# A change to a kernel

A Trainium2 kernel in Tile for eight cores. Each change is traced through the code before it is run; then its result is given, and at the end why.

## The inputs

From the reference program:

~~~python
kernel_name = 'mk_adj_resnorm_d2_adj_r2_c70108'
~~~

The reference program's inputs, by name, type and shape, before any split over the cores:

~~~text
x: bfloat16 [16, 512, 128]
adj: bfloat16 [16, 512, 512]
nodemask: bfloat16 [16, 512]
L0_gnn_weight: bfloat16 [256, 128]
L0_gnn_bias: bfloat16 [128]
L1_gnn_weight: bfloat16 [5, 128, 128]
L1_gnn_w_ih: bfloat16 [384, 128]
L1_gnn_w_hh: bfloat16 [384, 128]
L1_gnn_b_ih: bfloat16 [384]
L1_gnn_b_hh: bfloat16 [384]
~~~

## The kernel

This version passes the check below.

~~~python
from concourse import bass, mybir
from concourse.masks import make_identity
BF = mybir.dt.bfloat16
F32 = mybir.dt.float32
OP = mybir.AluOpType
AF = mybir.ActivationFunctionType
NL = 5
def input_shard_spec():
    ax = ("core_a", "core_b", "hbm")
    return {"x": (ax, None, None), "adj": (ax, None, None), "nodemask": (ax, None)}
def kernel(tc, ins, outs):
    nc = tc.nc
    out = outs[0]
    with (
        tc.sbuf_pool(name="sb", bufs=1) as sb,
        tc.psum_pool(name="ps", bufs=1) as ps,
    ):
        def S(shape, dt, name):
            return sb.tile(shape, dt, name=name, tag=name)
        def PS(shape, dt, bank):
            return ps.tile(shape, dt, name=bank, tag=bank)
        ident = S([128, 128], BF, "ident")
        make_identity(nc, ident[:])
        eps_t = S([128, 1], F32, "eps")
        mhalf = S([128, 4], F32, "mhalf")
        nc.gpsimd.memset(mhalf[:], -0.5)
        xn, adj = [], []
        for g in range(2):
            t = S([128, 4, 128], BF, f"xn{g}")
            nc.scalar.dma_start(out=t[:], in_=ins["x"][g].rearrange("(p k) d -> p k d", k=4))
            xn.append(t)
        for g in range(2):
            t = S([128, 4, 512], BF, f"adj{g}")
            nc.sync.dma_start(out=t[:], in_=ins["adj"][g].rearrange("(p k) j -> p k j", k=4))
            adj.append(t)
        w0 = S([128, 2, 128], BF, "w0")
        nc.scalar.dma_start(out=w0[:], in_=ins["L0_gnn_weight"][:, :].rearrange("(t f) o -> f t o", t=2))
        wih = S([128, 3, 128], BF, "wih")
        nc.scalar.dma_start(out=wih[:], in_=ins["L1_gnn_w_ih"][:, :].rearrange("(g c) d -> c g d", g=3))
        whh = S([128, 3, 128], BF, "whh")
        nc.scalar.dma_start(out=whh[:], in_=ins["L1_gnn_w_hh"][:, :].rearrange("(g c) d -> c g d", g=3))
        wl = S([128, NL, 128], BF, "wl")
        nc.sync.dma_start(out=wl[:], in_=ins["L1_gnn_weight"][:, :, :].rearrange("l d e -> d l e"))
        b0 = S([128, 128], BF, "b0")
        nc.gpsimd.dma_start(out=b0[:], in_=ins["L0_gnn_bias"][:].rearrange("(a o) -> a o", a=1).to_broadcast([128, 128]))
        bi = S([128, 3], BF, "bi")
        nc.gpsimd.dma_start(out=bi[:], in_=ins["L1_gnn_b_ih"][:].rearrange("(g c) -> c g", g=3), allow_slow_non_contiguous=True)
        bh = S([128, 3], BF, "bh")
        nc.gpsimd.dma_start(out=bh[:], in_=ins["L1_gnn_b_hh"][:].rearrange("(g c) -> c g", g=3), allow_slow_non_contiguous=True)
        nm = S([128, 2, 4], BF, "nm")
        nc.gpsimd.dma_start(out=nm[:], in_=ins["nodemask"][:, :].rearrange("g (p k) -> p g k", k=4))
        brz = S([128, 2], F32, "brz")
        nc.vector.tensor_tensor(brz[:], bi[:, 0:2], bh[:, 0:2], OP.add)
        bin_ = S([128, 1], F32, "bin")
        nc.vector.tensor_copy(bin_[:], bi[:, 2:3])
        bhn = S([128, 1], F32, "bhn")
        nc.vector.tensor_copy(bhn[:], bh[:, 2:3])
        nmf = S([128, 2, 4], F32, "nmf")
        nc.vector.tensor_copy(nmf[:], nm[:])
        def w_prep():
            wT = []
            for i, w in enumerate((wih, whh)):
                p = PS([128, 3, 128], BF, f"g1b{2 + i}")
                for c in range(3):
                    nc.tensor.transpose(p[:, c, :], w[:, c, :], ident[:])
                t = S([128, 3, 128], BF, f"wT{i}")
                nc.scalar.copy(t[:], p[:])
                wT.append(t)
            return wT
        def layernorm(y, dst, g, tag):
            st = S([128, 4, 6], F32, f"st{tag}{g}")
            mv = S([128, 4, 2], F32, f"mv{tag}{g}")
            for k in range(4):
                nc.vector.bn_stats(st[:, k, :], y[:, k, :])
            for k in range(4):
                nc.vector.bn_aggr(mv[:, k, :], st[:, k, :])
            ve = S([128, 4], F32, f"ve{tag}{g}")
            nc.vector.tensor_scalar(ve[:], mv[:, :, 1], 1e-5, None, OP.add)
            rstd = S([128, 4], F32, f"rstd{tag}{g}")
            nc.gpsimd.tensor_tensor(rstd[:], ve[:], mhalf[:], OP.pow)
            for k in range(4):
                nc.vector.tensor_scalar(dst[:, k, :], y[:, k, :], mv[:, k, 0:1], rstd[:, k:k + 1],
                                        OP.subtract, OP.mult)
        x1n, hT, A = [None, None], [None, None], [None, None]
        def layer0(g):
            px = PS([128, 4, 128], BF, f"g{g}b3")
            for k in range(4):
                nc.tensor.transpose(px[:, k, :], xn[g][:, k, :], ident[:])
            xT = S([128, 4, 128], BF, f"xT{g}")
            nc.scalar.copy(xT[:], px[:])
            xw1 = S([128, 4, 129], BF, f"xw1{g}")
            nc.gpsimd.memset(xw1[:, :, 128:129], 1.0)
            Qb = S([128, 4, 128], F32, f"Qb{g}")
            for h in range(2):
                pq = PS([128, 2, 2, 128], F32, f"g{g}b{h}")
                for k in range(2):
                    nc.tensor.matmul(pq[:, k], xT[:, 2 * h + k, :], w0[:], start=True, stop=True)
                nc.scalar.copy(xw1[:, 2 * h:2 * h + 2, 0:128], pq[:, :, 1, :])
                nc.vector.tensor_tensor(Qb[:, 2 * h:2 * h + 2, :], pq[:, :, 0, :],
                                        b0[:].unsqueeze(1).to_broadcast([128, 2, 128]), OP.add)
            At = S([128, 4, 512], BF, f"A{g}")
            nc.vector.tensor_scalar(At[:], adj[g][:], 0.0, None, OP.not_equal)
            A[g] = At
            adjv = adj[g][:].rearrange("p r (q c) -> p r c q", c=4)
            adjT = S([128, 4, 512], BF, f"adjT{g}")
            for c in range(4):
                pa = PS([128, 4, 128], BF, f"g{g}b{2 + c % 2}")
                for r in range(4):
                    nc.tensor.transpose(pa[:, r, :], adjv[:, r, c, :], ident[:])
                dst = adjT[:, c, :].rearrange("p (r q) -> p r q", r=4)
                if c % 2 == 0:
                    nc.scalar.copy(dst, pa[:])
                else:
                    nc.vector.tensor_copy(dst, pa[:])
            rs = S([128, 4], F32, f"rs{g}")
            pre = S([128, 4, 128], F32, f"pre{g}")
            y = S([128, 4, 128], F32, f"y{g}")
            for h in range(2):
                pp = PS([128, 2, 129], F32, f"g{g}b{h}")
                for k in range(2):
                    for c in range(4):
                        nc.tensor.matmul(pp[:, k, :], adjT[:, c, (2 * h + k) * 128:(2 * h + k + 1) * 128],
                                         xw1[:, c, :], start=(c == 0), stop=(c == 3))
                nc.vector.tensor_scalar(rs[:, 2 * h:2 * h + 2], pp[:, :, 128], 1e-8, None, OP.add)
                nc.vector.reciprocal(rs[:, 2 * h:2 * h + 2], rs[:, 2 * h:2 * h + 2])
                for k in range(2):
                    b = 2 * h + k
                    nc.vector.scalar_tensor_tensor(pre[:, b, :], pp[:, k, 0:128], rs[:, b:b + 1], Qb[:, b, :],
                                                   OP.mult, OP.add)
            nc.vector.scalar_tensor_tensor(y[:], pre[:], 0.0, xn[g][:], OP.max, OP.add)
            x1 = S([128, 4, 128], BF, f"x1{g}")
            layernorm(y, x1, g, "a")
            x1n[g] = x1
            ph = PS([128, 4, 128], BF, f"g{g}b3")
            for k in range(4):
                nc.tensor.transpose(ph[:, k, :], x1[:, k, :], ident[:])
            h0 = S([128, 512], BF, f"hT{g}_0")
            nc.scalar.copy(h0[:].rearrange("p (k q) -> p k q", k=4), ph[:])
            hT[g] = h0
        def gru(g, l):
            h = hT[g]
            pm = PS([128, 4, 128], F32, f"g{g}b3")
            for k in range(4):
                nc.tensor.matmul(pm[:, k, :], h[:, k * 128:(k + 1) * 128], wl[:, l, :], start=True, stop=True)
            m = S([128, 4, 128], BF, f"m{g}")
            nc.scalar.copy(m[:], pm[:])
            pr = PS([128, 512], F32, f"g{g}b0")
            pz = PS([128, 512], F32, f"g{g}b1")
            pn = PS([128, 512], F32, f"g{g}b2")
            nc.tensor.matmul(pr[:], wT[1][:, 0, :], h[:], start=True, stop=False)
            nc.tensor.matmul(pz[:], wT[1][:, 1, :], h[:], start=True, stop=False)
            nc.tensor.matmul(pn[:], wT[1][:, 2, :], h[:], start=True, stop=True)
            hnb = S([128, 512], BF, f"hnb{g}")
            nc.scalar.activation(hnb[:], pn[:], AF.Identity, bias=bhn[:])
            pg = PS([128, 4, 128], F32, f"g{g}b3")
            Av = A[g][:].rearrange("p r (q c) -> p r c q", c=4)
            for k in range(4):
                nc.tensor.matmul(pg[:], m[:, k, :], Av[:, k], start=(k == 0), stop=(k == 3))
            ag = S([128, 512], BF, f"ag{g}")
            nc.vector.tensor_copy(ag[:].rearrange("p (k q) -> p k q", k=4), pg[:])
            nc.tensor.matmul(pr[:], wT[0][:, 0, :], ag[:], start=False, stop=True)
            pi = PS([128, 512], F32, f"g{g}b3")
            nc.tensor.matmul(pi[:], wT[0][:, 2, :], ag[:], start=True, stop=True)
            nc.tensor.matmul(pz[:], wT[0][:, 1, :], ag[:], start=False, stop=True)
            r = S([128, 512], BF, f"r{g}")
            nc.scalar.activation(r[:], pr[:], AF.Sigmoid, bias=brz[:, 0:1])
            t = S([128, 512], BF, f"t{g}")
            nc.vector.tensor_tensor(t[:], r[:], hnb[:], OP.mult)
            u = S([128, 512], F32, f"u{g}")
            nc.vector.tensor_tensor(u[:], pi[:], t[:], OP.add)
            z = S([128, 512], BF, f"z{g}")
            nc.scalar.activation(z[:], pz[:], AF.Sigmoid, bias=brz[:, 1:2])
            n = S([128, 512], BF, f"n{g}")
            nc.scalar.activation(n[:], u[:], AF.Tanh, bias=bin_[:])
            omz = S([128, 512], BF, f"omz{g}")
            nc.vector.tensor_scalar(omz[:], z[:], -1.0, 1.0, OP.mult, OP.add)
            zh = S([128, 512], BF, f"zh{g}")
            nc.gpsimd.tensor_tensor(zh[:], z[:], h[:], OP.mult)
            e = S([128, 512], BF, f"e{g}")
            nc.vector.tensor_tensor(e[:], n[:], omz[:], OP.mult)
            h2 = S([128, 512], BF, f"hT{g}_{(l + 1) % 2}")
            nc.vector.tensor_tensor(h2[:], e[:], zh[:], OP.add)
            hT[g] = h2
        mine = S([128, 2, 4, 128], BF, "mine")
        every = S([128, 8, 2, 4, 128], BF, "every")
        def final(g):
            ph = PS([128, 4, 128], BF, f"g{g}b3")
            h = hT[g]
            for k in range(4):
                nc.tensor.transpose(ph[:, k, :], h[:, k * 128:(k + 1) * 128], ident[:])
            y = S([128, 4, 128], F32, f"y{g}")
            for k in range(4):
                nc.vector.scalar_tensor_tensor(y[:, k, :], ph[:, k, :], nmf[:, g, k:k + 1], x1n[g][:, k, :],
                                               OP.mult, OP.add)
            layernorm(y, mine[:, g], g, "b")
        layer0(0)
        wT = w_prep()
        layer0(1)
        for l in range(NL):
            for g in range(2):
                gru(g, l)
        for g in range(2):
            final(g)
        with tc.collective(replica_groups=[list(range(8))], shared_outs=[every[:]], sems=1) as cc:
            (recv,) = cc.sems
            inc = cc.remote_dma_broadcast_einops(every[:], mine[:], remote_sem=recv, repeat="R p g k d -> S p R g k d")
            cc.wait_inc(recv, inc, acquire=[every[:]])
        ov = out[:, :, :].rearrange("b (p k) d -> p b k d", k=4)
        ev = every[:].rearrange("p r g k d -> p (r g) k d")
        nc.sync.dma_start(out=ov[:, 0:8], in_=ev[:, 0:8])
        nc.scalar.dma_start(out=ov[:, 8:16], in_=ev[:, 8:16])
~~~

## The check

Each version is built for the chip and then run in the instruction-level simulator with its race detector on. The run must end, and the outputs must be finite and agree with the reference within bounds. A version can fail by a data race, a semaphore race, a deadlock, NaN or inf, wrong values, a read of memory that it has not written, or a refusal by the build. The simulator fills memory that was never written with NaN and refuses most reads of bytes that still belong to an earlier tile. Tile gives a tile its slot at its first write; tiles of one tag take their slots in the order in which the code first writes them, while other ready work may be reordered; a deadlock over slots is found when the kernel is built. The race detector takes semaphore waits and drains, with what follows from them, as order. Queue order serves between TensorE's matmuls and transposes, except in the row-tile case below; on another engine it does not order a compute instruction's write after an earlier compute instruction's read, whatever the distance. It also counts as data races, when nothing orders them, two engines on one PSUM bank and 32-partition quadrant, reads included; two matmuls from different row tiles of one tiling mode into one bank and quadrant; and two Pool instructions in which different Q7 cores both read or both write the same 16 partitions, the cores being counted from each operand's start partition. A wait on an engine's compute instruction covers its earlier compute instructions. Most reads of SBUF or PSUM bytes last written under another tensor's name are refused, padding included.

## Change 1, to the kernel above

~~~diff
--- before.py
+++ after.py
@@ -1,5 +1,10 @@
 from concourse import bass, mybir
 from concourse.masks import make_identity
+from concourse.libnrt import (
+    PhysicalAddress,
+    get_dma_mask_from_physical,
+    logical_to_physical_core_id,
+)
 BF = mybir.dt.bfloat16
 F32 = mybir.dt.float32
 OP = mybir.AluOpType
@@ -19,46 +24,53 @@
             return sb.tile(shape, dt, name=name, tag=name)
         def PS(shape, dt, bank):
             return ps.tile(shape, dt, name=bank, tag=bank)
+        xn = [S([128, 4, 128], BF, f"xn{g}") for g in range(2)]
+        adj = [S([128, 4, 512], BF, f"adj{g}") for g in range(2)]
+        w0 = S([128, 2, 128], BF, "w0")
+        wih = S([128, 3, 128], BF, "wih")
+        whh = S([128, 3, 128], BF, "whh")
+        wl = S([128, NL, 128], BF, "wl")
+        b0 = S([128, 128], BF, "b0")
+        bi = S([128, 3], BF, "bi")
+        bh = S([128, 3], BF, "bh")
+        nm = S([128, 2, 4], BF, "nm")
+        def ld_x(e, g):
+            e.dma_start(out=xn[g][:], in_=ins["x"][g].rearrange("(p k) d -> p k d", k=4))
+        def ld_adj(e, g):
+            e.dma_start(out=adj[g][:], in_=ins["adj"][g].rearrange("(p k) j -> p k j", k=4))
+        with tc.manual_schedule(engines={mybir.EngineType.SP}):
+            ld_x(nc.sync, 0)
+            ld_adj(nc.sync, 0)
+            ld_x(nc.sync, 1)
+            ld_adj(nc.sync, 1)
+            nc.sync.dma_start(out=wih[:], in_=ins["L1_gnn_w_ih"][:, :].rearrange("(g c) d -> c g d", g=3))
+            nc.sync.dma_start(out=whh[:], in_=ins["L1_gnn_w_hh"][:, :].rearrange("(g c) d -> c g d", g=3))
+            nc.sync.dma_start(out=wl[:], in_=ins["L1_gnn_weight"][:, :, :].rearrange("l d e -> d l e"))
+        nc.scalar.dma_start(out=w0[:], in_=ins["L0_gnn_weight"][:, :].rearrange("(t f) o -> f t o", t=2))
+        nc.gpsimd.dma_start(out=b0[:], in_=ins["L0_gnn_bias"][:].rearrange("(a o) -> a o", a=1).to_broadcast([128, 128]))
+        nc.gpsimd.dma_start(out=bi[:], in_=ins["L1_gnn_b_ih"][:].rearrange("(g c) -> c g", g=3), allow_slow_non_contiguous=True)
+        nc.gpsimd.dma_start(out=bh[:], in_=ins["L1_gnn_b_hh"][:].rearrange("(g c) -> c g", g=3), allow_slow_non_contiguous=True)
+        nc.gpsimd.dma_start(out=nm[:], in_=ins["nodemask"][:, :].rearrange("g (p k) -> p g k", k=4))
+        warm = S([128, 512], BF, "warm")
+        nc.vector.memset(warm[:], 0.0)
+        wps = PS([128, 512], F32, "g0b2")
+        for _ in range(9):
+            nc.tensor.matmul(wps[:], warm[:, 0:128], warm[:], start=True, stop=True)
         ident = S([128, 128], BF, "ident")
         make_identity(nc, ident[:])
-        eps_t = S([128, 1], F32, "eps")
         mhalf = S([128, 4], F32, "mhalf")
         nc.gpsimd.memset(mhalf[:], -0.5)
-        xn, adj = [], []
-        for g in range(2):
-            t = S([128, 4, 128], BF, f"xn{g}")
-            nc.scalar.dma_start(out=t[:], in_=ins["x"][g].rearrange("(p k) d -> p k d", k=4))
-            xn.append(t)
-        for g in range(2):
-            t = S([128, 4, 512], BF, f"adj{g}")
-            nc.sync.dma_start(out=t[:], in_=ins["adj"][g].rearrange("(p k) j -> p k j", k=4))
-            adj.append(t)
-        w0 = S([128, 2, 128], BF, "w0")
-        nc.scalar.dma_start(out=w0[:], in_=ins["L0_gnn_weight"][:, :].rearrange("(t f) o -> f t o", t=2))
-        wih = S([128, 3, 128], BF, "wih")
-        nc.scalar.dma_start(out=wih[:], in_=ins["L1_gnn_w_ih"][:, :].rearrange("(g c) d -> c g d", g=3))
-        whh = S([128, 3, 128], BF, "whh")
-        nc.scalar.dma_start(out=whh[:], in_=ins["L1_gnn_w_hh"][:, :].rearrange("(g c) d -> c g d", g=3))
-        wl = S([128, NL, 128], BF, "wl")
-        nc.sync.dma_start(out=wl[:], in_=ins["L1_gnn_weight"][:, :, :].rearrange("l d e -> d l e"))
-        b0 = S([128, 128], BF, "b0")
-        nc.gpsimd.dma_start(out=b0[:], in_=ins["L0_gnn_bias"][:].rearrange("(a o) -> a o", a=1).to_broadcast([128, 128]))
-        bi = S([128, 3], BF, "bi")
-        nc.gpsimd.dma_start(out=bi[:], in_=ins["L1_gnn_b_ih"][:].rearrange("(g c) -> c g", g=3), allow_slow_non_contiguous=True)
-        bh = S([128, 3], BF, "bh")
-        nc.gpsimd.dma_start(out=bh[:], in_=ins["L1_gnn_b_hh"][:].rearrange("(g c) -> c g", g=3), allow_slow_non_contiguous=True)
-        nm = S([128, 2, 4], BF, "nm")
-        nc.gpsimd.dma_start(out=nm[:], in_=ins["nodemask"][:, :].rearrange("g (p k) -> p g k", k=4))
         brz = S([128, 2], F32, "brz")
-        nc.vector.tensor_tensor(brz[:], bi[:, 0:2], bh[:, 0:2], OP.add)
         bin_ = S([128, 1], F32, "bin")
-        nc.vector.tensor_copy(bin_[:], bi[:, 2:3])
         bhn = S([128, 1], F32, "bhn")
-        nc.vector.tensor_copy(bhn[:], bh[:, 2:3])
         nmf = S([128, 2, 4], F32, "nmf")
-        nc.vector.tensor_copy(nmf[:], nm[:])
+        def small_prep():
+            nc.vector.tensor_tensor(brz[:], bi[:, 0:2], bh[:, 0:2], OP.add)
+            nc.vector.tensor_copy(bin_[:], bi[:, 2:3])
+            nc.vector.tensor_copy(bhn[:], bh[:, 2:3])
+            nc.vector.tensor_copy(nmf[:], nm[:])
+        wT = []
         def w_prep():
-            wT = []
             for i, w in enumerate((wih, whh)):
                 p = PS([128, 3, 128], BF, f"g1b{2 + i}")
                 for c in range(3):
@@ -66,7 +78,6 @@
                 t = S([128, 3, 128], BF, f"wT{i}")
                 nc.scalar.copy(t[:], p[:])
                 wT.append(t)
-            return wT
         def layernorm(y, dst, g, tag):
             st = S([128, 4, 6], F32, f"st{tag}{g}")
             mv = S([128, 4, 2], F32, f"mv{tag}{g}")
@@ -78,33 +89,36 @@
             nc.vector.tensor_scalar(ve[:], mv[:, :, 1], 1e-5, None, OP.add)
             rstd = S([128, 4], F32, f"rstd{tag}{g}")
             nc.gpsimd.tensor_tensor(rstd[:], ve[:], mhalf[:], OP.pow)
-            for k in range(4):
+            nmr = S([128, 4], F32, f"nmr{tag}{g}")
+            nc.vector.scalar_tensor_tensor(nmr[:], mv[:, :, 0], -1.0, rstd[:], OP.mult, OP.mult)
+            for k in range(2):
                 nc.vector.tensor_scalar(dst[:, k, :], y[:, k, :], mv[:, k, 0:1], rstd[:, k:k + 1],
                                         OP.subtract, OP.mult)
+            nc.gpsimd.tensor_scalar(dst[:, 2, :], y[:, 2, :], rstd[:, 2:3], nmr[:, 2:3], OP.mult, OP.add)
+            nc.scalar.activation(dst[:, 3, :], y[:, 3, :], AF.Identity, bias=nmr[:, 3:4], scale=rstd[:, 3:4])
         x1n, hT, A = [None, None], [None, None], [None, None]
-        def layer0(g):
-            px = PS([128, 4, 128], BF, f"g{g}b3")
+        xw1, Qb = [None, None], [None, None]
+        def layer0_x(g):
+            px = PS([128, 4, 128], BF, f"g{g}b1")
             for k in range(4):
                 nc.tensor.transpose(px[:, k, :], xn[g][:, k, :], ident[:])
             xT = S([128, 4, 128], BF, f"xT{g}")
             nc.scalar.copy(xT[:], px[:])
-            xw1 = S([128, 4, 129], BF, f"xw1{g}")
-            nc.gpsimd.memset(xw1[:, :, 128:129], 1.0)
-            Qb = S([128, 4, 128], F32, f"Qb{g}")
+            xw1[g] = S([128, 4, 129], BF, f"xw1{g}")
+            nc.gpsimd.memset(xw1[g][:, :, 128:129], 1.0)
+            Qb[g] = S([128, 4, 128], F32, f"Qb{g}")
             for h in range(2):
                 pq = PS([128, 2, 2, 128], F32, f"g{g}b{h}")
                 for k in range(2):
                     nc.tensor.matmul(pq[:, k], xT[:, 2 * h + k, :], w0[:], start=True, stop=True)
-                nc.scalar.copy(xw1[:, 2 * h:2 * h + 2, 0:128], pq[:, :, 1, :])
-                nc.vector.tensor_tensor(Qb[:, 2 * h:2 * h + 2, :], pq[:, :, 0, :],
+                nc.scalar.copy(xw1[g][:, 2 * h:2 * h + 2, 0:128], pq[:, :, 1, :])
+                nc.vector.tensor_tensor(Qb[g][:, 2 * h:2 * h + 2, :], pq[:, :, 0, :],
                                         b0[:].unsqueeze(1).to_broadcast([128, 2, 128]), OP.add)
-            At = S([128, 4, 512], BF, f"A{g}")
-            nc.vector.tensor_scalar(At[:], adj[g][:], 0.0, None, OP.not_equal)
-            A[g] = At
+        def layer0_a(g):
             adjv = adj[g][:].rearrange("p r (q c) -> p r c q", c=4)
             adjT = S([128, 4, 512], BF, f"adjT{g}")
             for c in range(4):
-                pa = PS([128, 4, 128], BF, f"g{g}b{2 + c % 2}")
+                pa = PS([128, 4, 128], BF, ["g0b2", "g1b2", "g0b3", "g1b3"][c])
                 for r in range(4):
                     nc.tensor.transpose(pa[:, r, :], adjv[:, r, c, :], ident[:])
                 dst = adjT[:, c, :].rearrange("p (r q) -> p r q", r=4)
@@ -120,14 +134,15 @@
                 for k in range(2):
                     for c in range(4):
                         nc.tensor.matmul(pp[:, k, :], adjT[:, c, (2 * h + k) * 128:(2 * h + k + 1) * 128],
-                                         xw1[:, c, :], start=(c == 0), stop=(c == 3))
+                                         xw1[g][:, c, :], start=(c == 0), stop=(c == 3))
                 nc.vector.tensor_scalar(rs[:, 2 * h:2 * h + 2], pp[:, :, 128], 1e-8, None, OP.add)
                 nc.vector.reciprocal(rs[:, 2 * h:2 * h + 2], rs[:, 2 * h:2 * h + 2])
                 for k in range(2):
                     b = 2 * h + k
-                    nc.vector.scalar_tensor_tensor(pre[:, b, :], pp[:, k, 0:128], rs[:, b:b + 1], Qb[:, b, :],
+                    nc.vector.scalar_tensor_tensor(pre[:, b, :], pp[:, k, 0:128], rs[:, b:b + 1], Qb[g][:, b, :],
                                                    OP.mult, OP.add)
-            nc.vector.scalar_tensor_tensor(y[:], pre[:], 0.0, xn[g][:], OP.max, OP.add)
+                nc.vector.scalar_tensor_tensor(y[:, 2 * h:2 * h + 2], pre[:, 2 * h:2 * h + 2], 0.0,
+                                               xn[g][:, 2 * h:2 * h + 2], OP.max, OP.add)
             x1 = S([128, 4, 128], BF, f"x1{g}")
             layernorm(y, x1, g, "a")
             x1n[g] = x1
@@ -137,52 +152,60 @@
             h0 = S([128, 512], BF, f"hT{g}_0")
             nc.scalar.copy(h0[:].rearrange("p (k q) -> p k q", k=4), ph[:])
             hT[g] = h0
+            At = S([128, 4, 512], BF, f"A{g}")
+            nc.vector.tensor_scalar(At[:], adj[g][:], 0.0, None, OP.not_equal)
+            A[g] = At
+        HF = [slice(0, 256), slice(256, 512)]
         def gru(g, l):
             h = hT[g]
             pm = PS([128, 4, 128], F32, f"g{g}b3")
             for k in range(4):
                 nc.tensor.matmul(pm[:, k, :], h[:, k * 128:(k + 1) * 128], wl[:, l, :], start=True, stop=True)
             m = S([128, 4, 128], BF, f"m{g}")
-            nc.scalar.copy(m[:], pm[:])
+            nc.scalar.copy(m[:, 0:2], pm[:, 0:2])
+            nc.vector.tensor_copy(m[:, 2:4], pm[:, 2:4])
             pr = PS([128, 512], F32, f"g{g}b0")
             pz = PS([128, 512], F32, f"g{g}b1")
             pn = PS([128, 512], F32, f"g{g}b2")
             nc.tensor.matmul(pr[:], wT[1][:, 0, :], h[:], start=True, stop=False)
             nc.tensor.matmul(pz[:], wT[1][:, 1, :], h[:], start=True, stop=False)
+            pg = PS([128, 4, 128], F32, f"g{g}b3")
+            Av = A[g][:].rearrange("p r (q c) -> p r c q", c=4)
+            for k in range(4):
+                nc.tensor.matmul(pg[:], m[:, k, :], Av[:, k], start=(k == 0), stop=(k == 3))
             nc.tensor.matmul(pn[:], wT[1][:, 2, :], h[:], start=True, stop=True)
             hnb = S([128, 512], BF, f"hnb{g}")
+            ag = S([128, 512], BF, f"ag{g}")
+            agv = ag[:].rearrange("p (k q) -> p k q", k=4)
+            nc.scalar.copy(agv[:, 0:2], pg[:, 0:2])
+            nc.vector.tensor_copy(agv[:, 2:4], pg[:, 2:4])
             nc.scalar.activation(hnb[:], pn[:], AF.Identity, bias=bhn[:])
-            pg = PS([128, 4, 128], F32, f"g{g}b3")
-            Av = A[g][:].rearrange("p r (q c) -> p r c q", c=4)
-            for k in range(4):
-                nc.tensor.matmul(pg[:], m[:, k, :], Av[:, k], start=(k == 0), stop=(k == 3))
-            ag = S([128, 512], BF, f"ag{g}")
-            nc.vector.tensor_copy(ag[:].rearrange("p (k q) -> p k q", k=4), pg[:])
             nc.tensor.matmul(pr[:], wT[0][:, 0, :], ag[:], start=False, stop=True)
             pi = PS([128, 512], F32, f"g{g}b3")
             nc.tensor.matmul(pi[:], wT[0][:, 2, :], ag[:], start=True, stop=True)
             nc.tensor.matmul(pz[:], wT[0][:, 1, :], ag[:], start=False, stop=True)
             r = S([128, 512], BF, f"r{g}")
-            nc.scalar.activation(r[:], pr[:], AF.Sigmoid, bias=brz[:, 0:1])
             t = S([128, 512], BF, f"t{g}")
-            nc.vector.tensor_tensor(t[:], r[:], hnb[:], OP.mult)
-            u = S([128, 512], F32, f"u{g}")
-            nc.vector.tensor_tensor(u[:], pi[:], t[:], OP.add)
+            n = S([128, 512], BF, f"n{g}")
             z = S([128, 512], BF, f"z{g}")
+            omz = S([128, 512], BF, f"omz{g}")
+            zh = S([128, 512], BF, f"zh{g}")
+            e = S([128, 512], BF, f"e{g}")
+            h2 = S([128, 512], BF, f"hT{g}_{(l + 1) % 2}")
+            for s in HF:
+                nc.scalar.activation(r[:, s], pr[:, s], AF.Sigmoid, bias=brz[:, 0:1])
+                nc.vector.tensor_tensor(t[:, s], r[:, s], hnb[:, s], OP.mult)
+                nc.vector.scalar_tensor_tensor(pi[:, s], pi[:, s], bin_[:], t[:, s], OP.add, OP.add)
             nc.scalar.activation(z[:], pz[:], AF.Sigmoid, bias=brz[:, 1:2])
-            n = S([128, 512], BF, f"n{g}")
-            nc.scalar.activation(n[:], u[:], AF.Tanh, bias=bin_[:])
-            omz = S([128, 512], BF, f"omz{g}")
-            nc.vector.tensor_scalar(omz[:], z[:], -1.0, 1.0, OP.mult, OP.add)
-            zh = S([128, 512], BF, f"zh{g}")
+            nc.gpsimd.tensor_scalar(omz[:], z[:], -1.0, 1.0, OP.mult, OP.add)
             nc.gpsimd.tensor_tensor(zh[:], z[:], h[:], OP.mult)
-            e = S([128, 512], BF, f"e{g}")
-            nc.vector.tensor_tensor(e[:], n[:], omz[:], OP.mult)
-            h2 = S([128, 512], BF, f"hT{g}_{(l + 1) % 2}")
-            nc.vector.tensor_tensor(h2[:], e[:], zh[:], OP.add)
+            for s in HF:
+                nc.scalar.activation(n[:, s], pi[:, s], AF.Tanh)
+                nc.vector.tensor_tensor(e[:, s], n[:, s], omz[:, s], OP.mult)
+                nc.vector.tensor_tensor(h2[:, s], e[:, s], zh[:, s], OP.add)
             hT[g] = h2
-        mine = S([128, 2, 4, 128], BF, "mine")
-        every = S([128, 8, 2, 4, 128], BF, "every")
+        mine = [S([128, 4, 128], BF, f"mine{g}") for g in range(2)]
+        every = [S([128, 8, 512], BF, f"every{g}") for g in range(2)]
         def final(g):
             ph = PS([128, 4, 128], BF, f"g{g}b3")
             h = hT[g]
@@ -192,20 +215,38 @@
             for k in range(4):
                 nc.vector.scalar_tensor_tensor(y[:, k, :], ph[:, k, :], nmf[:, g, k:k + 1], x1n[g][:, k, :],
                                                OP.mult, OP.add)
-            layernorm(y, mine[:, g], g, "b")
-        layer0(0)
-        wT = w_prep()
-        layer0(1)
+            layernorm(y, mine[g], g, "b")
+        layer0_x(0)
+        layer0_a(0)
+        layer0_x(1)
+        small_prep()
+        w_prep()
+        layer0_a(1)
         for l in range(NL):
             for g in range(2):
                 gru(g, l)
-        for g in range(2):
-            final(g)
-        with tc.collective(replica_groups=[list(range(8))], shared_outs=[every[:]], sems=1) as cc:
-            (recv,) = cc.sems
-            inc = cc.remote_dma_broadcast_einops(every[:], mine[:], remote_sem=recv, repeat="R p g k d -> S p R g k d")
-            cc.wait_inc(recv, inc, acquire=[every[:]])
-        ov = out[:, :, :].rearrange("b (p k) d -> p b k d", k=4)
-        ev = every[:].rearrange("p r g k d -> p (r g) k d")
-        nc.sync.dma_start(out=ov[:, 0:8], in_=ev[:, 0:8])
-        nc.scalar.dma_start(out=ov[:, 8:16], in_=ev[:, 8:16])
+        ov = out[:, :, :].rearrange("(r g) (p k) d -> g p r (k d)", g=2, k=4)
+        with tc.collective(replica_groups=[list(range(8))], shared_outs=[every[0][:], every[1][:]], sems=2) as cc:
+            for g in range(2):
+                final(g)
+                mv = mine[g][:].rearrange("p k d -> p (k d)")
+                for arm in tc.SwitchCoreId([mybir.EngineType.Pool, mybir.EngineType.SP], n=512):
+                    rank = arm.logical % 8
+                    if rank == 0:
+                        cc.wait_entry_barrier(synchronizes=[every[g][:]])
+                        cc.wait_inc(cc.sems[g], sum_inc(arm), acquire=[every[g][:]])
+                        nc.sync.dma_start(out=ov[g][:, 1:8, :], in_=every[g][:, 1:8, :])
+                        continue
+                    root = logical_to_physical_core_id(arm.logical - rank, arm.node_id_4, trn_type="TRN2")
+                    pa = PhysicalAddress.from_phys(root)
+                    cc.remote_dma(every[g][:, rank, :], mv, remote_sem=cc.sems[g], pid=pa.pnc, routing_id=pa.rid,
+                                  dma_engine_mask=get_dma_mask_from_physical(arm.pa.phys, root))
+                nc.scalar.dma_start(out=ov[g][:, 0, :], in_=mv)
+def sum_inc(arm):
+    base = arm.logical - arm.logical % 8
+    total = 0
+    root = logical_to_physical_core_id(base, arm.node_id_4, trn_type="TRN2")
+    for r in range(1, 8):
+        src = logical_to_physical_core_id(base + r, arm.node_id_4, trn_type="TRN2")
+        total += bin(get_dma_mask_from_physical(src, root)).count("1")
+    return total
~~~

### Trace

1. Hunks in order.
 - Imports: three physical-address helpers.
 - Loads: input tiles are declared first. x, adj, wih, whh and wl move to the SP queue inside `tc.manual_schedule`. `warm` and `wps` (tag g0b2) carry nine matmuls. `eps_t` goes, and the four small bias operations move into `small_prep`.
 - `w_prep` appends to an outer `wT`.
 - `layernorm`: new `nmr`; rows k=2 and k=3 move to Pool and ScalarE.
 - `layer0` splits into `layer0_x` (px now on g{g}b1) and `layer0_a` (pa on g0b2, g1b2, g0b3, g1b3; y by halves; `At` last).
 - `gru`: m and ag copies are split between two engines, pg is issued before pn, pi is updated in place in PSUM, and the tail runs in halves.
 - `mine` and `every` become two tiles each.
 - Ending: a gather to rank 0 replaces the broadcast, with two semaphores and `SwitchCoreId` arms.

2. Loads. Each of the ten input tiles has its own tag and one DMA writer, and that writer is traced before any reader. `small_prep()` runs before `w_prep()` and the first `gru`, so brz, bin_, bhn and nmf are written before `bias=bhn[:]`. nmf is first read in `final`. `eps_t` had no reader. `ident` is now made after the warm matmuls, which read only `warm`, and `nc.vector.memset(warm[:], 0.0)` covers all 512 columns.

3. Warm matmuls: `wps` is [128,512] fp32, one bank. All nine use start=True on TensorE, so queue order serves among them. The next g0b2 tile is pa at c=0 of `layer0_a(0)`, also written by TensorE. Nothing reads wps, so no stale value reaches an output. pa is written by PE transposes, which overwrite.

4. PSUM tags by hand, bufs=1 each.
 - `layer0_x(0)`: px g0b1, pq g0b0, pq g0b1. The second pq waits for the xT copy of px, which pq needs anyway.
 - `layer0_a(0)`: pa g0b2, g1b2, g0b3, g1b3, then pp g0b0, g0b1, then ph g0b3.
 - `layer0_x(1)`: g1b1, g1b0, g1b1.
 - `w_prep`: g1b2, g1b3.
 - `layer0_a(1)`: g0b2, g1b2, g0b3, g1b3, g1b0, g1b1, g1b3.
 Could a slot holder wait on a later tile of its own tag? Every pa is released by one copy into adjT, every pq by two reads, and w_prep's p by its ScalarE copy. None of those reads needs a later tile. ph of g=0 is read into h0 before pa c=2 of g=1 takes g0b3. No cycle.

5. pa shape: [128,4,128] bf16 is 1 KiB, and each transpose writes 128 contiguous 2-byte elements from an even start. The Trainium skill's PSUM page states that such pairs land at their own addresses.

6. Layernorm algebra: nmr = mean·(-1)·rstd, and rows 2 and 3 compute y·rstd + nmr, which equals (y − mean)·rstd. The Pool instruction reads y, rstd and nmr, all SBUF fp32, with two scalars of one dtype. ScalarE takes [128,1] scale and bias pointers. The three engines write disjoint rows of dst, and the later transposes or DMAs depend on all of them. In `final`, y is SBUF too, so Pool never touches PSUM. All operands start at partition 0, so Q7 core k serves the same partitions in each Pool instruction.

7. y by halves: h=0 writes y[:,0:2] from pre[:,0:2], and h=1 writes y[:,2:4]. Together all four rows are written before `bn_stats` reads them.

8. GRU, l=0, g=0. pm on g0b3 is read by ScalarE rows 0:2 and VectorE rows 2:4. Do two engines meet on one bank and quadrant? They would if nothing ordered them. Both accesses are to one tile, and Tile serializes any same-bank pair of two engines within a tensor, reads included. The same covers the pg copies and pi between VectorE and Tanh.

9. Accumulation: pr is opened on g0b0 and pz on g0b1, then pg on g0b3 and pn on g0b2, then pr and pz are closed with start=False. Does any start=True fall in an open group's bank? pg and pi are on b3 and pn on b2, so the bits of b0 and b1 stay set. pg on g0b3 waits for both pm copies, and pi on g0b3 for both pg copies. ag needs those same copies, so there is no cycle.

10. In-place pi: `scalar_tensor_tensor(pi[:, s], pi[:, s], bin_[:], t[:, s], OP.add, OP.add)` has one PSUM tensor input, one SBUF input and a pointer scalar. The output is fp32, a 4-byte PSUM write. Tanh then reads pi without bias, and bin_ has been added exactly once. Halves 0:256 and 256:512 cover everything. omz = 1−z on Pool reads SBUF z.

11. h tags: l=0 reads hT_0 and writes hT_1, l=2 the same, and l=4 ends in hT_1. At l=1, the hT_0 slot is reused after pm, pr, pz, pn and zh of l=0 have read it. h2 is written in two halves, both before the next matmul over `h[:]`.

12. Output layout: b = 2r+g, and `(r g) (p k) d -> g p r (k d)` gives [128,8,512] per g. every[g] is [128,8,512] and mv is [128,512], so shapes agree. Rank r's block lands in every[g][:, r], matching the former (r g) order.

13. Gather on rank 0: `cc.wait_inc(cc.sems[g], sum_inc(arm), acquire=[every[g][:]])` precedes the read of every[g][:, 1:8]. Senders 1 to 7 each write one disjoint slice. Row 0 of every is never written; is it read? The DMA takes 1:8 only, and row 0 of out comes from mv, so no unwritten byte is read. Each g has its own semaphore and one wait for the total, so early increments of g=1 cannot meet g=0's wait.

14. Count: sum_inc adds the mask popcounts of ranks 1 to 7 with the same source and root formula that the senders use. Whether remote_dma posts exactly one increment per mask bit is not printed; the skill's account of one +1 per participating engine agrees with it.

15. Could the arms deadlock? The root's wait for g=0 needs the peers' g=0 sends, which precede their `final(1)`. A peer's send needs only its own mine[g] and the entry protocol. Root's Pool work for `final(1)` may sit behind the wait, but peers do not depend on it. No cycle among printed lines. How a sender honours the entry barrier inside remote_dma is not printed.

16. Non-root cores write only ov[g][:,0] of their own out, with their own mine, while the former code filled out on every core. If outputs of cores 1 to 7 were compared, they would be incomplete. The kernel prints no output placement, so this stays open. The `nc.scalar.dma_start` after the arms is correct on rank 0, where mv is rank 0's block.

17. Weighing: compute changes close on dependencies and bank order. The riskiest access is the root's read of every[g][:, 1:8], closed by the `wait_inc` with the summed count. Remaining doubt lies in the root-only output and the hand count of increments. The forecast is a pass; incomplete peer outputs would be the likeliest failure.

Verdict before the run: it passes the check (chance of passing: 69 in 100).

### Result

The version passed the check.

## Why change 1 passed

A near version read memory that it had not written, or went out of bounds:

~~~text
concourse.bass_interp.WorkerFailure: Worker process crashed during simulation: 2 (exit code 1)
Worker 2 raised RuntimeError: Attempt to read data for sbuf tensor every0_152 (id: 27) accessed memory that's uninitialized
~~~

From that version to this one:

~~~diff
--- before.py
+++ after.py
@@ -231,9 +231,10 @@
                 final(g)
                 mv = mine[g][:].rearrange("p k d -> p (k d)")
-                for arm in tc.SwitchCoreId([mybir.EngineType.Pool], n=512):
+                for arm in tc.SwitchCoreId([mybir.EngineType.Pool, mybir.EngineType.SP], n=512):
                     rank = arm.logical % 8
                     if rank == 0:
                         cc.wait_entry_barrier(synchronizes=[every[g][:]])
                         cc.wait_inc(cc.sems[g], sum_inc(arm), acquire=[every[g][:]])
+                        nc.sync.dma_start(out=ov[g][:, 1:8, :], in_=every[g][:, 1:8, :])
                         continue
                     root = logical_to_physical_core_id(arm.logical - rank, arm.node_id_4, trn_type="TRN2")
@@ -241,5 +242,4 @@
                     cc.remote_dma(every[g][:, rank, :], mv, remote_sem=cc.sems[g], pid=pa.pnc, routing_id=pa.rid,
                                   dma_engine_mask=get_dma_mask_from_physical(arm.pa.phys, root))
-                nc.sync.dma_start(out=ov[g][:, 1:8, :], in_=every[g][:, 1:8, :])
                 nc.scalar.dma_start(out=ov[g][:, 0, :], in_=mv)
 def sum_inc(arm):
~~~

The place most open to breakage is the read of `every[g][:, 1:8, :]`. Each sender's `cc.remote_dma(every[g][:, rank, :], mv, ...)` goes to `root`, so only rank 0's `every` tiles are ever filled, and there only slices 1 to 7.

The passing version issues the `nc.sync.dma_start` from `every[g]` inside `if rank == 0:`, with `mybir.EngineType.SP` added to the switch so that the arm can hold it. Inside that arm the read waits for the count announced by `cc.wait_inc(cc.sems[g], sum_inc(arm), acquire=[every[g][:]])`. This `wait_inc` itself holds no engine; later accesses to the acquired buffers wait.

The near version issued the same DMA after the loop over arms, so every core ran it. No peer sends to worker 2, and worker 2's own arm announces no count; what the join pads up there is a count, which cannot supply data. Hence "Worker 2 raised RuntimeError" on `every0_152`, "uninitialized". The message names tensor and worker, not the reading instruction; this DMA is the only read of `every[g]` in the printed code, and it is the line that moved.

The deciding rule, reading only bytes that were written on that core, comes from the message and the check. `out` slice 0 comes from `mine`, so the unwritten slice 0 of `every` is never read.

On a chip. No chip run of this version is shown, and a pass in the simulator leaves that open.

The trace in hindsight. The forecast was right. Step 13 covers rank 0: only 1:8 is read, behind the summed count. Step 16 noted that other cores write only slice 0, but no step said that the arm's placement keeps them from reading `every`.

False: step 1, "x, adj, wih, whh and wl move to the SP queue": adj and wl were already on `nc.sync`; x, wih and whh move. Also step 1, "the four small bias operations": three handle biases, and the fourth copies the node mask into nmf. Step 2, "ten input tiles": there are twelve, since xn and adj are two each. Step 15, "may sit behind the wait": this `wait_inc` executes nothing and holds no engine.

Step 14 rested on an assumed one increment per mask bit, and step 15 on the unseen entry protocol. The pass settles for the simulator that the count is met and that root-only rows satisfy the check.

To carry over. When a broadcast becomes a gather to one core, check that every read of the receive buffer sits in the receiving core's arm, because the other cores' copies are never written and no count at the join fills them.
